# A change to a kernel

A Trainium2 kernel in raw Bass. Each change is traced through the code before it is run; then its result is given, and at the end why.

## The inputs

The reference program's inputs, by name, type and shape:

~~~text
L0_attn_x: float32 [8, 512, 128]
L0_attn_Wq: float32 [128, 128]
L0_attn_bq: float32 [128]
L0_attn_Wk: float32 [128, 128]
L0_attn_bk: float32 [128]
L0_attn_Wv: float32 [128, 128]
L0_attn_bv: float32 [128]
L0_attn_Wo: float32 [128, 128]
L0_attn_bo: float32 [128]
L0_ffn_W1: float32 [8, 128, 512]
L0_ffn_b1: float32 [8, 512]
L0_ffn_W2: float32 [8, 512, 128]
L0_ffn_b2: float32 [8, 128]
L0_ffn_Wr: float32 [128, 8]
L0_ffn_br: float32 [8]
L1_attn_Wq: float32 [128, 128]
L1_attn_Wk: float32 [128, 128]
L1_attn_Wv: float32 [128, 128]
L1_attn_Wo: float32 [128, 128]
L1_ffn_router_w: float32 [16, 128]
L1_ffn_router_b: float32 [16]
L1_ffn_w1: float32 [16, 128, 512]
L1_ffn_b1: float32 [16, 512]
L1_ffn_w2: float32 [16, 512, 128]
L1_ffn_b2: float32 [16, 128]
~~~

## The kernel

This version passes the check below. Parts that the changes do not touch are left out, as marked.

~~~python
from contextlib import ExitStack
import concourse.bass as bass
import numpy as np
from concourse import mybir
ALU = mybir.AluOpType
ACT = mybir.ActivationFunctionType
F32 = mybir.dt.float32
BF16 = mybir.dt.bfloat16
I32 = mybir.dt.int32
U32 = mybir.dt.uint32
AX_X = mybir.AxisListType.X
P = 128
D = 128
BATCHES, SEQ = 8, 512
TOKENS = BATCHES * SEQ
NT = TOKENS // P
GT = SEQ // P
NG = NT // GT
HEADS = 16
HD = D // HEADS
# ... lines 21 to 23 left out
CAPACITY = -(-5 * TOKENS * 2 // (4 * 16))
E0, S0 = 8, 2
E1, S1 = 16, CAPACITY // P
MOE = [dict(E=E0, S=S0, tiles=TOKENS * 2 // (S0 * P) + E0 - 1), dict(E=E1, S=S1, tiles=E1)]
assert CAPACITY == S1 * P
SLOTS = max(m["tiles"] * m["S"] * P for m in MOE)
PAIRS = 2 * TOKENS
REGION = TOKENS + S0 * P
SPARE = MOE[0]["tiles"] * S0 * P - PAIRS
ROW = D + 1
TAG = 65536.0
NEG = -3.0e38
WROW = FC * P + FC * D + FC + D
# ... lines 37 to 45 stand in the diff
def constant_layout():
    at, out = 0, {}
    for name, n in [("ident", P), ("before", P), ("ones", P), ("tokid", NT), ("eoff", E1),
                    ("region", E1), ("jtab", 16), ("tile", MOE[0]["tiles"]),
                    ("tilerow", MOE[0]["tiles"]),
                    ("trash", SLOTS // P), ("blockmask", D), ("headmask", HEADS),
                    ("rope_c", SEQ), ("rope_s", SEQ)]:
# ... lines 53 to 91 left out
def build(nc, x_in, cst_in, w_in, ex0_in, ex1_in, out):
# ... lines 93 to 96 left out
    with ctx:
        def sb(name, shape, dt=F32):
            return ctx.enter_context(nc.sbuf_tensor(name, shape, dt))
        def sem(name):
            return ctx.enter_context(nc.semaphore(name))
        X = sb("X", [P, NT, D])
# ... lines 103 to 109 left out
        XS = sb("XS", [P, 2, GT, D])
        XT = sb("XT", [P, 2, SEQ])
        PS = ctx.enter_context(nc.psum_tensor("PS", [P, 8 * 512], F32))
        def bank(n, a=0, b=512):
            return PS[:, 512 * n + a:512 * n + b]
# ... lines 115 to 117 left out
        def wt(name):
            a, n = WL[name]
            return WT[:, a:a + n]
        ident = cst("ident")
# ... lines 122 to 140 left out
        cv = Carver()
# ... lines 142 to 161 left out
        XP = cv([RING, S1, ROW])
        XPT = cv([PAIR, S1 * P])
        HT = cv([PAIR, FC, S1 * P])
        YS = cv([RING, S1, D])
# ... lines 166 to 179 stand in the diff
        OT = cv([SEQ])
        RD = cv([GT, 4])
        AO = cv([GT, D])
        AT = cv([SEQ])
        cv.at = at_weights
        QF = cv([2, 2, SEQ])
        QT = cv([2, SEQ])
        QR = cv([2, 2, SEQ])
        QP = cv([2, PARTS, 2, SEQ], BF16)
        assert cv.at <= at_main
        cv = Carver()
# ... lines 191 to 195 left out
        LKF = cv([2, GT, D])
        LV = cv([2, GT, D + 1])
        BD = cv([2, D + HEADS])
        LRD = cv([2, GT, HEADS])
        LDN = cv([2, GT, HEADS])
        LAO = cv([2, GT, D])
        LAT = cv([2, SEQ])
        ZERO = sb("ZERO", [P, S0, ROW])
        ones_bf = sb("ones_bf", [P, P], BF16)
        before_bf = sb("before_bf", [P, P], BF16)
# ... lines 206 to 213 stand in the diff
        s_dve, s_pool_chain = sem("dve_step"), sem("pool_step")
        s_var, s_sd = sem("variance_ready"), sem("deviation_ready")
        s_xs, s_tr, s_xt = sem("xs_ready"), sem("xs_transposed"), sem("xt_ready")
# ... lines 217 to 230 left out
        s_comb = sem("group_combined")
        s_out = sem("out_stored")
        s_proj, s_rope, s_rot = sem("projected"), sem("rope_read"), sem("qk_roped")
# ... lines 234 to 242 stand in the diff
        s_av, s_ot = sem("av_done"), sem("av_copied")
        s_tp, s_td = sem("av_transposed"), sem("av_normalised")
        s_ap, s_at, s_op, s_od = sem("ao_transposed"), sem("at_copied"), sem("wo_done"), sem("residual_done")
# ... lines 246 to 288 left out
        def _(sp):
            xs, n = x_in.rearrange("(t p) d -> p t d", p=P), NT // XCHUNKS
            for c in range(XCHUNKS):
                if c == 1:
                    sp.dma_start(CST[:, :], cst_in).then_inc(s_cst, 16)
                    sp.dma_start(WT[:, :], w_in).then_inc(s_wt, 16)
                sp.dma_start(X[:, n * c:n * c + n, :], xs[:, n * c:n * c + n, :]).then_inc(s_x[c], 16)
            sp.wait_ge(s_zero, 1)
            for e in range(E1):
                sp.dma_start(BUFS[1][e * REGION:e * REGION + CAPACITY, :].rearrange("(p r) c -> p r c", p=P),
                             ZERO[:, 0:1, :].to_broadcast((P, S1, ROW))).then_inc(s_cleared, 16)
# ... lines 300 to 307 stand in the diff
                if not (isinstance(i, int) and i == 0):
                    sp.wait_ge(s_comb, i * 2 + (f * NG + u - 1))
                for k in range(2):
                    sp.dma_start(YC[:, u, k], src[:, k, bass.ds(i * (2 * GT) + u * GT, GT), :])\
# ... lines 312 to 316 left out
            def moe(L):
# ... lines 318 to 333 left out
                def load(i, c):
                    tau, r = i * RING + c, c % RING
                    if S == S0:
                        row = sp.value_load(TS[0:1, bass.ds(tau, 1)], min_val=0, max_val=E0 * REGION + SPARE - S0 * P)
                        e = sp.value_load(ET[0:1, bass.ds(tau, 1)], min_val=0, max_val=E0 - 1)
                    else:
                        row, e = tau * REGION, tau
                    if not (isinstance(i, int) and i == 0 and c < RING):
                        sp.wait_ge(s_yc, T0 + tau - (RING - 1))
                    sp.dma_start(XP[:, r, 0:S, :], buf[bass.ds(row, S * P), :]
                                 .rearrange("(j p) c -> p j c", p=P)).then_inc(s_xp[r], 16)
                    sp.dma_start(WE[:, r, :], ex[bass.ds(e, 1)].rearrange("o p n -> p (o n)"))\
                      .then_inc(s_we[r], 16)
# ... lines 347 to 349 left out
                for i in range(0, whole):
                    for c in range(RING):
                        load(i, RING + c)
                for c in range(RING * (whole + 1), tiles):
                    load(0, c)
                for r in range(RING):
                    sp.wait_ge(s_yo[r], scattered0(f + 1, r))
                fetch(L, 0, 0)
                fetch(L, 0, 1)
# ... lines 359 to 417 stand in the diff
                elif kind == ATTN:
                    attention(L)
            L = len(SUBLAYERS) - 1
            res = out.rearrange("(t p) d -> p t d", p=P)
            def deliver(i, u):
                t0 = i * (2 * GT) + u * GT
                sp.wait_ge(s_comb, i * 2 + (NG * ffn_of(L) + u + 1))
                sp.dma_start(res[:, bass.ds(t0, GT), :], X[:, bass.ds(t0, GT), :]).then_inc(s_out, 16)
# ... lines 426 to 431 left out
            sp.wait_ge(s_out, 16 * NG)
        @block.gpsimd
        def _(pool):
# ... lines 435 to 462 left out
            def attention(L):
                pool.wait_ge(s_comb, NG * (ffn_of(L) - 1) + 1)
                pool.memset(QS[64:STACK], 0.0).then_inc(s_fill, 1)
                pool.memset(KS[64:STACK], 1.0).then_inc(s_fill, 1)
                pool.wait_ge(s_fill, 2)
                for i in range(0, NG // 2):
                    for u in range(2):
                        pool.wait_ge(s_rope, i * 8 + (4 * u + 4))
                        pool.tensor_tensor(QF[:, u], QF[:, u], QT[:, :, :], ALU.add).then_inc(s_rot, 1)
                        pool.wait_ge(s_hi, i * 2 + u + 1)
# ... lines 473 to 488 stand in the diff
                elif kind == ATTN:
                    attention(L)
        @block.scalar
        def _(act):
            def deviation(L, i=None, u=0):
                if i is None and not fused(L):
# ... lines 495 to 500 left out
            def transposed_group(L, i, u):
                act.wait_ge(s_tr, i * 2 + (NG * L + u + 1))
                act.activation(XT[:, u, :], bank(u), ACT.Copy).then_inc(s_xt, 1)
            def moe(L):
# ... lines 505 to 511 left out
                def rows(i, u, more=True):
# ... lines 513 to 541 left out
            def attention(L):
                deviation(L)
                def ahead(i, u):
                    deviation(L, i, u)
                    transposed_group(L, i, u)
                def split(i, u):
                    act.wait_ge(s_rot, i * 2 + (u + 1))
                    if not (isinstance(i, int) and i == 0):
                        act.wait_ge(s_qd[u], i * STORES)
                    act.activation(QP[:, u, 0], QF[:, u], ACT.Copy).then_inc(s_hi, 1)
                    act.wait_ge(s_r1, i * 2 + (u + 1))
                    act.activation(QP[:, u, 1], QR[:, u], ACT.Copy).then_inc(s_mid, 1)
                def step(i):
                    ahead(i, 1)
                    split(i, 0)
                    ahead(i + 1, 0)
                    split(i, 1)
                ahead(0, 0)
                step(0)
                for i in range(1, NG // 2 - 1):
                    step(i)
# ... lines 563 to 610 stand in the diff
                    n = i * 2 + (u + 1)
                    act.wait_ge(s_lq, n)
                    act.activation(LQE[:, u], bank(4), ACT.Exp).then_inc(s_lqe, 1)
                    act.wait_ge(s_lk, n)
                    if not (isinstance(i, int) and i == 0):
                        act.wait_ge(s_kv, n - 2)
                    act.activation(LV[:, u, :, 0:D],
                                   PS[:, 1024:2048].rearrange("p (a b) -> p a b", a=GT)[:, :, D:2 * D],
                                   ACT.Copy).then_inc(s_lv, 1)
# ... lines 620 to 622 left out
                def back(i, u):
                    n = i * 2 + (u + 1)
                    act.wait_ge(s_la, n)
                    act.activation(LAT[:, u], bank(7), ACT.Copy).then_inc(s_lat, 1)
# ... lines 627 to 650 left out
        def _(pe):
            pe.wait_ge(s_cst, 16)
            pe.wait_ge(s_wt, 16)
            def transpose_group(L, i, u):
                pe.wait_ge(s_xs, i * 2 + (NG * L + u + 1))
                for j in range(GT):
                    mm = pe.transpose(bank(u, P * j, P * j + P), XS[:, u, j, :], ident)
                mm.then_inc(s_tr, 1)
            def moe(L):
# ... lines 660 to 664 left out
                def logits(i, u):
# ... lines 666 to 668 left out
                    for j in range(GT):
                        mm = pe.matmul(bank(2 + u, E * j, E * j + E), XT[:, u, P * j:P * j + P], wr,
# ... lines 671 to 683 left out
                def step(i, u):
                    ranks(i, u)
                    if not (isinstance(i, int) and i == NG // 2 - 1 and u == 1):
                        logits(i + u, 1 - u)
                    if not (isinstance(i, int) and i == NG // 2 - 1):
                        transpose_group(L, i + 1, u)
# ... lines 690 to 704 left out
                def turn(i, c):
# ... lines 706 to 709 left out
                    for s in range(S):
                        mm = pe.transpose(bank(4, P * s, P * s + P), XP[:, r, s, 0:D], ident)
                    mm.then_inc(s_xpt, 1)
                def hidden(i, c):
# ... lines 714 to 716 left out
                    for q in range(FC):
                        if not (isinstance(i, int) and i == 0 and c == 0 and q < chunks_held(S)):
                            pe.wait_ge(s_g, tau * FC + (T0 * FC + q + 1 - chunks_held(S)))
                        for a in range(0, N, 512):
                            b = min(N, a + 512)
                            mm = pe.matmul(hidden_chunk(S, q)[:, a:b],
                                           WE[:, r, q * P:q * P + P], XPT[:, c % PAIR, a:b], start=True, stop=True)
                        mm.then_inc(s_h, 1)
                def outputs(i, c):
# ... lines 726 to 729 left out
                    for s in range(S):
                        for q in range(FC):
                            mm = pe.matmul(PS[:, 3072 + P * s:3072 + P * s + P], HT[:, c % PAIR, q, P * s:P * s + P],
# ... lines 733 to 738 left out
                def steps(i):
                    for c in range(1, RING + 1):
                        turn(i, c + 1)
                        hidden(i, c)
                        outputs(i, c - 1)
# ... lines 744 to 752 left out
            def attention(L):
                def front(i, u):
                    pe.wait_ge(s_xt, i * 2 + (NG * L + u + 1))
                    first = isinstance(i, int) and i == 0 and u == 0
                    for n, w in enumerate(("wq", "wqr", "wk", "wkr")):
                        if not first:
                            pe.wait_ge(s_rope, i * 8 + (4 * u + n - 3))
                        pe.matmul(bank(2 + n), wt(w), XT[:, u, :], start=True, stop=True).then_inc(s_proj, 1)
                    if not first:
                        pe.wait_ge(s_va, i * 2 + u)
                    for j in range(GT):
                        mm = pe.matmul(bank(6, P * j, P * j + P), XT[:, u, P * j:P * j + P], wt("wv"),
                                       start=True, stop=True)
                    mm.then_inc(s_proj, 1)
                def step(i):
                    front(i, 0)
                    transpose_group(L, i, 1)
                    front(i, 1)
                    transpose_group(L, i + 1, 0)
                transpose_group(L, 0, 0)
                step(0)
                for i in range(1, NG // 2 - 1):
                    step(i)
                front(NG // 2 - 1, 0)
# ... lines 777 to 890 stand in the diff
                    transpose_group(L, i, u)
                def f2(i, u):
                    n = i * 2 + (u + 1)
                    pe.wait_ge(s_xt, n + NG * L)
                    pe.matmul(bank(4), wt("lq"), XT[:, u, :], start=True, stop=True).then_inc(s_lq, 1)
                def f3(i, u):
# ... lines 897 to 900 left out
                    for j in range(GT):
                        mm = pe.matmul(KVb[:, j, :], XT[:, u, P * j:P * j + P], wt("lkv"), start=True, stop=True)
                    mm.then_inc(s_lk, 1)
                def b1(i, u):
# ... lines 905 to 908 left out
                    for j in range(GT):
                        mm = pe.matmul(bank(4, 0, D + 1), LKF[:, u, j, :], LV[:, u, j, :],
                                       start=(j == 0), stop=(j == GT - 1))
                    mm.then_inc(s_kv, 1)
                def b2(i, u):
                    n = i * 2 + (u + 1)
                    pe.wait_ge(s_bd, n)
                    for j in range(GT):
                        mm = pe.matmul(PS[:, 2560 + 256 * j:2560 + 256 * j + D + HEADS],
                                       LQF[:, u, P * j:P * j + P], BD[:, u, :], start=True, stop=True)
                    mm.then_inc(s_ln, 1)
                def b3(i, u):
                    n = i * 2 + (u + 1)
                    pe.wait_ge(s_lao, n)
                    for j in range(GT):
                        mm = pe.transpose(bank(7, P * j, P * j + P), LAO[:, u, j, :], ident)
                    mm.then_inc(s_la, 1)
                def b4(i, u):
                    n = i * 2 + (u + 1)
                    pe.wait_ge(s_lat, n)
                    for j in range(GT):
                        mm = pe.matmul(bank(7, P * j, P * j + P), LAT[:, u, P * j:P * j + P], wt("lo"),
# ... lines 931 to 968 left out
        def _(dve):
            chain = Chain(dve, s_dve)
            def group_stats(t0):
                for j in range(GT):
                    ins = dve.bn_stats(BST[:, bass.ds(t0 + j, 1), :].rearrange("p a b -> p (a b)"),
                                       X[:, bass.ds(t0 + j, 1), :].rearrange("p a b -> p (a b)"))
                return ins
# ... lines 976 to 1198 left out
            def attention(L):
# ... lines 1200 to 1205 left out
                def rope(i, u):
# ... lines 1207 to 1219 left out
                    dve.tensor_tensor(VA[:, bass.ds(i * (2 * GT) + GT * u, GT), :, 0:HD],
                                      bank(6).rearrange("p (t h d) -> p t h d", t=GT, h=HEADS),
                                      wt("bv").rearrange("p (h d) -> p h d", h=HEADS).unsqueeze(1)
                                      .to_broadcast((P, GT, HEADS, HD)), ALU.add).then_inc(s_va, 1)
                def step(i, u, i2, u2):
                    arrive(L, i2, u2, chain)
                    rope(i, u)
                    scale(L, i2, u2, chain)
                    norm(i2, u2)
# ... lines 1229 to 1232 left out
                chain(dve.memset(VA[:, :, :, HD:HD + 1], 1.0))
                step(0, 0, 0, 1)
                step(0, 1, 1, 0)
                for i in range(1, last):
                    step(i, 0, i, 1)
                    step(i, 1, i + 1, 0)
                step(last, 0, last, 1)
# ... lines 1240 to 1291 stand in the diff
                def f1(i, u):
                    if isinstance(i, int) and i == 0:
                        normalise(L, i, u)
                    else:
                        normalise(L, i, u, (s_tr, i * 2 + (NG * L + u - 1)))
                def f2(i, u, steps):
# ... lines 1298 to 1302 left out
                    dve.scalar_tensor_tensor(out=LQF[:, u], in0=bank(4), scalar=0.0, in1=LQM[:, u],
                                             op0=ALU.max, op1=ALU.add).then_inc(s_lqf, 1)
# ... lines 1305 to 1326 left out
                def b4(i, u, steps):
# ... lines 1328 to 1330 left out
                    xb = X[:, bass.ds(t0, GT), :]
# ... lines 1332 to 1361 left out
            dve.tensor_copy(before_bf[:, :], cst("before"))
            chain(dve.tensor_copy(ones_bf[:, :], cst("ones")))
            for L, kind in enumerate(SUBLAYERS):
                finish_stats(L)
                if kind in (FFN0, FFN1):
                    moe(L)
                elif kind == ATTN:
# ... lines 1369 to 1379 stand in the diff
    from concourse.bass_utils import run_bass_kernel_spmd as _run
    a = {k: np.asarray(v) for k, v in inputs.items()}
    turned = (np.arange(D) // HD) * HD + (np.arange(D) + HD // 2) % HD
# ... lines 1383 to 1421 left out
~~~

## The check

Each version is built for the chip and then run in the instruction-level simulator with its race detector on. The run must end, and the outputs must be finite and agree with the reference within bounds. A version can fail by a data race, a semaphore race, a deadlock, NaN or inf, wrong values, a read of memory that it has not written, or a refusal by the build. The simulator fills memory that was never written with NaN and refuses most reads of bytes that still belong to an earlier tile. The race detector takes semaphore waits and drains, with what follows from them, as order. Queue order serves between TensorE's matmuls and transposes, except in the row-tile case below; on another engine it does not order a compute instruction's write after an earlier compute instruction's read, whatever the distance. It also counts as data races, when nothing orders them, two engines on one PSUM bank and 32-partition quadrant, reads included; two matmuls from different row tiles of one tiling mode into one bank and quadrant; and two Pool instructions in which different Q7 cores both read or both write the same 16 partitions, the cores being counted from each operand's start partition. A wait on an engine's compute instruction covers its earlier compute instructions. Most reads of SBUF or PSUM bytes last written under another tensor's name are refused, padding included.

## Change 1, to the kernel above

~~~diff
--- before.py
+++ after.py
@@ -37,9 +37,15 @@
 FFN0, ATTN, FFN1, LINATTN = range(4)
 SUBLAYERS = [FFN0, ATTN, FFN0, FFN1, LINATTN, FFN1]
 PARTS = 3
-QK_ROWS = PARTS * PARTS * HD
+PRODUCTS = PARTS * PARTS
+QK_ROWS = PRODUCTS * HD
 STACK = 96
 M_ROW = QK_ROWS
+HALF = 64
+GROUPS = NG * 4
+QK_RING = 4
+HI_RING = 3
+AHEAD = 2
 XCHUNKS = 4
 RING = 4
 PAIR = 2
@@ -166,14 +172,15 @@
         IDF = cv([RING, 3, S1])
         ID = cv([RING, S1], U32)
         cv = Carver()
-        QS = cv([2, HEADS, SEQ], BF16)
-        KS = cv([2, HEADS, SEQ], BF16)
+        QS = cv([QK_RING, 4, SEQ], BF16)
+        KS = cv([QK_RING, 4, SEQ], BF16)
+        QH = cv([HI_RING, 2, SEQ], BF16)
+        KH = cv([HI_RING, 2, SEQ], BF16)
         at_weights = cv.at
         PT = cv([2, 4, GT, SEQ])
         at_main = cv.at
         VA = cv([NT, HEADS, HD + 1])
-        VB = cv([2, GT, HEADS, HD + 1])
-        MX = cv([HEADS, GT])
+        MX = cv([2, 4, GT])
         NMB = cv([4 * GT], BF16)
         NMF = cv([2, 4 * GT])
         NMT = cv([P], BF16)
@@ -206,8 +213,7 @@
         BUFS = [nc.dram_tensor("dispatched0", (E0 * REGION + SPARE, ROW), F32).ap(),
                 nc.dram_tensor("dispatched1", (E1 * REGION, ROW), F32).ap()]
         YK = nc.dram_tensor("expert_out", (PAIRS + SLOTS, D), F32).ap()
-        QKD = nc.dram_tensor("qk_parts", (BATCHES, 2, 2 * PARTS - 1, P, SEQ), BF16).ap()
-        ZD = nc.dram_tensor("zero_rows", (2, 4 * SEQ), BF16).ap()
+        QKD = nc.dram_tensor("qk_parts", (BATCHES, 2, PARTS, P, SEQ), BF16).ap()
         s_x = [sem(f"x_loaded{c}") for c in range(XCHUNKS)]
         s_cst, s_wt = sem("cst_loaded"), sem("weights_loaded")
         s_zero, s_cleared = sem("zeros_made"), sem("scratch_cleared")
@@ -234,9 +240,9 @@
         s_hi, s_r1, s_mid, s_lo = sem("hi_part"), sem("rest1"), sem("mid_part"), sem("lo_part")
         s_qd = [sem(f"qk_parts_stored{u}") for u in range(2)]
         s_va, s_fill = sem("v_copied"), sem("stack_filled")
-        s_vb = sem("v_batch_copied")
-        s_st = [[sem(f"stack_in{u}{g}") for g in range(4)] for u in range(2)]
-        s_nmi = [sem(f"max_rows_in{g}") for g in range(4)]
+        s_st = [sem(f"stack_in{r}") for r in range(QK_RING)]
+        s_hi_in = [sem(f"upper_stack_in{r}") for r in range(HI_RING)]
+        s_nmi = [sem(f"max_rows_in{r}") for r in range(QK_RING)]
         s_e, s_exp = sem("scores_done"), sem("exp_done")
         s_m, s_mr = sem("max_scores_done"), sem("max_done")
         s_nmf, s_nmp, s_nmt = sem("negmax_ready"), sem("negmax_transposed"), sem("negmax_copied")
@@ -300,8 +306,6 @@
             for a in range(E0 * REGION, E0 * REGION + SPARE, S0 * P):
                 sp.dma_start(BUFS[0][a:a + S0 * P, :].rearrange("(p r) c -> p r c", p=P),
                              ZERO[:, :, :]).then_inc(s_cleared, 16)
-            sp.dma_start(ZD.rearrange("a b -> (a b)").rearrange("(a b) -> a b", a=8),
-                         ZERO.rearrange("p a b -> p (a b)")[0:8, 0:256].bitcast(BF16)).then_inc(s_cleared, 16)
             def fetch(L, i, u):
                 f = ffn_of(L)
                 src = YK[0:PAIRS, :].rearrange("(k t p) c -> p k t c", k=2, p=P)
@@ -359,59 +363,56 @@
                 if L + 1 < len(SUBLAYERS) and not fused(L + 1):
                     fetches(L)
             def attention(L):
-                def store(b, u):
+                def store(b):
                     sp.wait_ge(s_lo, b + 1)
-                    for w, a, n in ((0, 0, PARTS), (1, 0, PARTS), (1, PARTS, PARTS - 1)):
-                        sp.dma_start(QKD[bass.ds(b, 1), w, a:a + n].rearrange("o a r t -> r (o a) t"),
-                                     QP[:, u, 0:n, w, :]).then_inc(s_qd[u], 16)
-                def load(b, par, g):
-                    hs = slice(4 * g, 4 * g + 4)
+                    u = b % 2
+                    for w in range(2):
+                        sp.dma_start(QKD[b, w].rearrange("a r t -> r a t"), QP[:, u, :, w, :]).then_inc(s_qd[u], 16)
+                def load(G):
+                    b, g, r, z = G // 4, G % 4, G % QK_RING, G % HI_RING
+                    q, k = [QKD[b, w].rearrange("a (d h) t -> (a d) (h t)", h=HEADS) for w in range(2)]
+                    own = slice(4 * g * SEQ, 4 * (g + 1) * SEQ)
+                    upper = slice((4 * g + 2) * SEQ, 4 * (g + 1) * SEQ)
                     n = PARTS * HD
-                    q, k = [QKD[bass.ds(b, 1), w].rearrange("o a (d h) t -> (o a d) (h t)", h=HEADS)
-                            [:, 4 * g * SEQ:4 * (g + 1) * SEQ] for w in range(2)]
-                    for turn in range(PARTS):
-                        sp.dma_start(QS[turn * n:turn * n + n, par, hs, :].rearrange("r h t -> r (h t)"),
-                                     q[0:n]).then_inc(s_st[par][g], 16)
-                        sp.dma_start(KS[turn * n:turn * n + n, par, hs, :].rearrange("r h t -> r (h t)"),
-                                     k[turn * HD:turn * HD + n]).then_inc(s_st[par][g], 16)
-                    sp.dma_start(QS[M_ROW:M_ROW + 2, par, hs, :],
-                                 ZD.rearrange("a (h t) -> a h t", h=4)).then_inc(s_st[par][g], 16)
-                pieces = [(b, g) for b in range(2) for g in range(4)]
+                    def again(rows, times):
+                        return rows.unsqueeze(0).to_broadcast((times, rows.shape[0], rows.shape[1]))
+                    if G >= HI_RING:
+                        sp.wait_ge(s_m, 8 * (G - HI_RING) + 8)
+                    if G >= QK_RING:
+                        sp.wait_ge(s_e, 16 * (G - QK_RING) + 16)
+                    sp.dma_start(QS[0:QK_ROWS, r].rearrange("r h t -> r (h t)"), again(q[0:n, own], PARTS))\
+                      .then_inc(s_st[r], 16)
+                    sp.dma_start(QH[HALF:HALF + 2 * n, z].rearrange("r h t -> r (h t)"), again(q[0:n, upper], 2))\
+                      .then_inc(s_hi_in[z], 16)
+                    sp.dma_start(QH[HALF + 2 * n:P, z].rearrange("r h t -> r (h t)"), q[0:HALF - 2 * n, upper])\
+                      .then_inc(s_hi_in[z], 16)
+                    for part in range(PARTS):
+                        rows, times = k[HD * part:HD * part + HD], min(PARTS, (HALF - n * part) // HD)
+                        sp.dma_start(KS[n * part:n * part + n, r].rearrange("r h t -> r (h t)"),
+                                     again(rows[:, own], PARTS)).then_inc(s_st[r], 16)
+                        sp.dma_start(KH[HALF + n * part:HALF + n * part + HD * times, z].rearrange("r h t -> r (h t)"),
+                                     again(rows[:, upper], times)).then_inc(s_hi_in[z], 16)
                 sp.wait_ge(s_fill, 2)
                 for n in range(NG):
                     if n + 2 < NG:
                         fetch(L - 1, n // 2 + 1, n % 2)
-                    store(n, n % 2)
-                    for b, g in pieces[:0 if n < 2 else 2]:
-                        if g == 0:
-                            sp.wait_ge(s_qd[b], STORES * (n // 2 + (n % 2 >= b)))
-                        load(b, b, g)
-                        pieces.remove((b, g))
-                sp.wait_ge(s_qd[0], STORES * NG // 2)
-                sp.wait_ge(s_qd[1], STORES * NG // 2)
-                def iteration(i, par, lo, hi):
-                    for g in range(4):
-                        gg = g - 1 if g else 3
-                        has = (i >= 0 if g == 0 else i + 1 < NG) if lo else True
-                        if has and not (lo and g == 0 and i >= NG):
-                            bb = i if g == 0 else i + 1
-                            pp = par if g == 0 else 1 - par
-                            sp.wait_ge(s_nmt, bb * 4 + gg + 1)
-                            for k in range(2):
-                                sp.dma_start(
-                                    QS[M_ROW + k:M_ROW + k + 1, pp, 4 * gg:4 * gg + 4, :]
-                                    .rearrange("o h (a t) -> o (h a) t", t=P),
-                                    NMT[16 * k:16 * k + 16, :]).then_inc(s_nmi[gg], 16)
-                        if (not lo) or (0 <= i and i + 2 < NG):
-                            sp.wait_ge(s_e, i * 64 + 16 * g + 16)
-                            load(i + 2, par, g)
-                iteration(-1, 1, True, True)
-                iteration(0, 0, True, True)
-                for i in range(0, (LOOP_HI - 3) // 2):
-                    iteration(i * 2 + 1, 1, False, False)
-                    iteration(i * 2 + 2, 0, False, False)
-                for i in range(LOOP_HI - 2, NG + 1):
-                    iteration(i, i % 2, True, True)
+                    store(n)
+                    if n == 2:
+                        sp.wait_ge(s_qd[0], STORES)
+                        for G in range(HI_RING):
+                            load(G)
+                for G in range(-1, GROUPS):
+                    H = G + 3
+                    if HI_RING <= H < GROUPS:
+                        if H % 4 == 0:
+                            sp.wait_ge(s_qd[H // 4 % 2], STORES * (H // 8 + 1))
+                        load(H)
+                    if G + 1 < GROUPS:
+                        r = (G + 1) % QK_RING
+                        sp.wait_ge(s_nmt, G + 2)
+                        for k in range(2):
+                            sp.dma_start(QS[M_ROW + k:M_ROW + k + 1, r].rearrange("o h (a t) -> o (h a) t", t=P),
+                                         NMT[16 * k:16 * k + 16, :]).then_inc(s_nmi[r], 16)
             for L, kind in enumerate(SUBLAYERS):
                 if kind in (FFN0, FFN1):
                     moe(L)
@@ -473,16 +474,6 @@
                         pool.tensor_tensor(QR[:, u], QF[:, u], QP[:, u, 0], ALU.subtract).then_inc(s_r1, 1)
                         pool.wait_ge(s_mid, i * 2 + u + 1)
                         pool.tensor_tensor(QP[:, u, 2], QR[:, u], QP[:, u, 1], ALU.subtract).then_inc(s_lo, 1)
-                def values(i, par, wait):
-                    if wait:
-                        pool.wait_ge(s_av, i * 4)
-                    pool.tensor_copy(VB[:, 1 - par], VA[:, bass.ds(i * GT + GT, GT)]).then_inc(s_vb, 1)
-                pool.wait_ge(s_va, NG)
-                values(-1, 1, False)
-                values(0, 0, False)
-                for i in range(0, (LOOP_HI - 1) // 2):
-                    values(i * 2 + 1, 1, True)
-                    values(i * 2 + 2, 0, True)
             for L, kind in enumerate(SUBLAYERS):
                 if kind in (FFN0, FFN1):
                     moe(L)
@@ -563,48 +554,36 @@
                 ahead(NG // 2 - 1, 1)
                 split(NG // 2 - 1, 0)
                 split(NG // 2 - 1, 1)
-                def iteration(i, par, peeled):
-                    has_m = not peeled or i + 1 < NG
-                    has_e = not peeled or 0 <= i < NG
-                    for s in range(HEADS):
-                        g, j = s // 4, s % 4
-                        if has_e:
-                            exp(i, par, s, 0)
-                            exp(i, par, s, 1)
-                        if j == 0 and (not peeled or 0 <= 4 * i + g - 2 < 4 * NG):
-                            G = i * 4 + (g - 2)
-                            act.wait_ge(s_av, G + 1)
-                            if not (peeled and 4 * i + g - 2 == 0):
-                                act.wait_ge(s_tp, G)
-                            act.activation(OT[:, :], bank(6), ACT.Copy).then_inc(s_ot, 1)
-                        if j == 3:
-                            b, gg = (i, 3) if g == 0 else (i + 1, g - 1)
-                            if not peeled or (0 <= b < NG):
-                                act.wait_ge(s_nmp, b * 4 + gg + 1)
-                                if not (peeled and b == 0 and gg == 0):
-                                    bb, g2 = (b, gg - 1) if gg else (b - 1, 3)
-                                    act.wait_ge(s_nmi[g2], bb * 32 + 32)
-                                act.activation(NMT[0:32, :], bank(7, 0, P)[0:32, :], ACT.Copy).then_inc(s_nmt, 1)
-                        if s == 8 and (not peeled or 0 <= i - 1 < NG):
-                            act.wait_ge(s_ap, i)
-                            act.activation(AT[:, :], bank(7), ACT.Copy).then_inc(s_at, 1)
-                        if has_e:
-                            exp(i, par, s, 2)
-                            exp(i, par, s, 3)
-                def exp(i, par, s, k):
-                    g, j = s // 4, s % 4
-                    act.wait_ge(s_e, i * 64 + (4 * s + k + 1))
-                    if k == 0 and j == 0 and not (isinstance(i, int) and 4 * i + g < 2):
-                        act.wait_ge(s_av, i * 4 + g - 1)
-                    act.activation(PT[:, g % 2, j, k, :], bank(4 + k % 2),
+                def exp(G, j, k):
+                    act.wait_ge(s_e, 16 * G + 4 * j + k + 1)
+                    if k == 0 and j == 0 and G >= 2:
+                        act.wait_ge(s_av, G - 1)
+                    act.activation(PT[:, G % 2, j, k, :], bank(4 + k % 2),
                                    ACT.Exp, scale=float(1.0 / np.sqrt(HD))).then_inc(s_exp, 1)
-                iteration(-1, 1, True)
-                iteration(0, 0, True)
-                for i in range(0, (LOOP_HI - 1) // 2):
-                    iteration(i * 2 + 1, 1, False)
-                    iteration(i * 2 + 2, 0, False)
-                for i in range(LOOP_HI, NG + 1):
-                    iteration(i, i % 2, True)
+                def step(G, j):
+                    has_e = 0 <= G < GROUPS
+                    if j == 0 and G >= 6 and G % 4 == 2:
+                        act.wait_ge(s_ap, G // 4)
+                        act.activation(AT[:, :], bank(7), ACT.Copy).then_inc(s_at, 1)
+                    if has_e:
+                        exp(G, j, 0)
+                        exp(G, j, 1)
+                    if j == 0 and 0 <= G - 2:
+                        act.wait_ge(s_av, G - 1)
+                        if G > 2:
+                            act.wait_ge(s_tp, G - 2)
+                        act.activation(OT[:, :], bank(6), ACT.Copy).then_inc(s_ot, 1)
+                    if j == 1 and 0 <= G + 1 < GROUPS:
+                        act.wait_ge(s_nmp, G + 2)
+                        if G >= 0:
+                            act.wait_ge(s_nmi[G % QK_RING], 32 * (G // QK_RING + 1))
+                        act.activation(NMT[0:32, :], bank(7, 0, P)[0:32, :], ACT.Copy).then_inc(s_nmt, 1)
+                    if has_e:
+                        exp(G, j, 2)
+                        exp(G, j, 3)
+                for G in range(-AHEAD, GROUPS + 3):
+                    for j in range(4):
+                        step(G, j)
             def linear(L):
                 deviation(L)
                 def front(i, u):
@@ -777,114 +756,96 @@
                 transpose_group(L, NG // 2 - 1, 1)
                 front(NG // 2 - 1, 1)
                 pe.wait_ge(s_va, NG + 1)
-                def iteration(i, par, peeled):
-                    has_m = not peeled or i + 1 < NG
-                    has_e = not peeled or 0 <= i < NG
-                    for s in range(HEADS):
-                        g, j = s // 4, s % 4
-                        if has_e and j == 0:
-                            pe.wait_ge(s_nmi[g], i * 32 + 32)
-                        if has_e:
-                            scores(i, par, s, 0)
-                            scores(i, par, s, 1)
-                        if has_m:
-                            if j == 0:
-                                pe.wait_ge(s_st[1 - par][g], half(i, 1, par) * LOADS)
-                            maxima(i, par, s, 0)
-                        has_w = not peeled or 0 <= 4 * i + g - 1 < 4 * NG
-                        if has_w:
-                            weigh(i, par, g, j, peeled)
-                        if has_e:
-                            scores(i, par, s, 2)
-                            scores(i, par, s, 3)
-                        if has_m:
-                            maxima(i, par, s, 1)
-                        misc(i, par, s, peeled)
-                def half(i, ahead, par):
-                    if isinstance(i, int):
-                        return (i + ahead) // 2 + 1
-                    return HALF[0] + (1 if (par == 1 and ahead == 1) else 0)
-                def scores(i, par, s, k):
-                    if not (isinstance(i, int) and i == 0 and s == 0 and k < 2):
-                        pe.wait_ge(s_exp, i * 64 + (4 * s + k - 1))
-                    pe.matmul(bank(4 + k % 2), KS[0:STACK, par, s, P * k:P * k + P], QS[0:STACK, par, s, :],
+                def scores(G, j, k):
+                    if G > 0 or j > 0 or k >= 2:
+                        pe.wait_ge(s_exp, 16 * G + 4 * j + k - 1)
+                    pe.matmul(bank(4 + k % 2), KS[0:STACK, G % QK_RING, j, P * k:P * k + P], QS[0:STACK, G % QK_RING, j, :],
                               start=True, stop=True).then_inc(s_e, 1)
-                def maxima(i, par, s, w):
-                    if not (isinstance(i, int) and i == -1 and s == 0):
-                        pe.wait_ge(s_mr, i * 32 + (32 + 2 * s + w - 1))
-                    for a in range(2 * w, 2 * w + 2):
-                        mm = pe.matmul(bank(a), QS[0:STACK, 1 - par, s, P * a:P * a + P], KS[0:STACK, 1 - par, s, :],
-                                       start=True, stop=True)
-                    mm.then_inc(s_m, 1)
-                def weigh(i, par, g, k, peeled):
-                    gg = (g - 1) % 4
-                    vpar = par if g else 1 - par
+                def maxima(G, j, w):
+                    n = 2 * j + w
+                    head, a, r, z = n // GT, n % GT, G % QK_RING, G % HI_RING
+                    if 8 * G + n >= 2:
+                        pe.wait_ge(s_mr, 8 * G + n - 1)
+                    pe.matmul(bank(2 * w), QS[0:HALF, r, head, P * a:P * a + P], KS[0:HALF, r, head, :],
+                              start=True, stop=True)
+                    pe.matmul(bank(2 * w + 1), QH[HALF:P, z, head, P * a:P * a + P], KH[HALF:P, z, head, :],
+                              start=True, stop=True).then_inc(s_m, 1)
+                def weigh(G, k):
                     if k == 0:
-                        pe.wait_ge(s_exp, i * 64 + 16 * g)
-                        if not (peeled and 4 * i + g - 1 == 0):
-                            pe.wait_ge(s_ot, i * 4 + g - 1)
-                        if g == 1:
-                            pe.wait_ge(s_vb, i + 1)
+                        pe.wait_ge(s_exp, 16 * G + 16)
+                        if G > 0:
+                            pe.wait_ge(s_ot, G)
                     for j in range(4):
-                        h = 4 * gg + j
-                        mm = pe.matmul(bank(6)[32 * j:32 * j + HD + 1, :], VB[:, vpar, k, h, :],
-                                       PT[:, gg % 2, j, k, :], start=(k == 0), stop=(k == GT - 1))
+                        mm = pe.matmul(bank(6)[32 * j:32 * j + HD + 1, :], VA[:, G // 4 * GT + k, G % 4 * 4 + j, :],
+                                       PT[:, G % 2, j, k, :], start=(k == 0), stop=(k == GT - 1))
                     if k == GT - 1:
                         mm.then_inc(s_av, 1)
-                def misc(i, par, s, peeled):
-                    g, j = s // 4, s % 4
-                    def earlier(what, n):
-                        n_int = n if isinstance(n, int) else None
-                        if n_int is None or n_int > 0:
-                            pe.wait_ge(what, n)
-                    def clamp(n, top):
-                        return max(0, min(n, top)) if isinstance(n, int) else n
-                    if j == 1:
-                        if peeled and not 0 <= 4 * i + g - 2 < 4 * NG:
-                            return
-                        G = i * 4 + (g - 2)
-                        earlier(s_nmt, clamp(i * 4 + g + 3, 4 * NG))
-                        earlier(s_td, G)
-                        if g == 2:
-                            earlier(s_at, clamp(i, NG))
-                        if g == 3:
-                            earlier(s_od, clamp(i, NG))
-                        pe.wait_ge(s_ot, G + 1)
-                        for a in range(GT):
-                            mm = pe.transpose(bank(7, P * a, P * a + P), OT[:, P * a:P * a + P], ident)
-                        mm.then_inc(s_tp, 1)
-                    if j == 2:
-                        b, gg = (i, 3) if g == 0 else (i + 1, g - 1)
-                        if peeled and not 0 <= b < NG:
-                            return
-                        earlier(s_td, clamp(i * 4 + (g - 1), 4 * NG))
-                        earlier(s_nmt, b * 4 + gg)
-                        pe.wait_ge(s_nmf, b * 4 + gg + 1)
-                        pe.transpose(bank(7, 0, P)[0:32, :], NMF.rearrange("p a b -> p (a b)"), ident)\
-                            .then_inc(s_nmp, 1)
-                    if s in (7, 11) and (not peeled or 0 <= i - 1 < NG):
-                        earlier(s_nmt, clamp(i * 4 + g + 4, 4 * NG))
-                        earlier(s_td, clamp(i * 4 + (g - 1), 4 * NG))
-                        if s == 7:
-                            for a in range(GT):
-                                mm = pe.transpose(bank(7, P * a, P * a + P), AO[:, a, :], ident)
-                            mm.then_inc(s_ap, 1)
+                def negmax(G):
+                    pe.wait_ge(s_nmf, G + 1)
+                    pe.transpose(bank(7, 0, P)[0:32, :], NMF.rearrange("p a b -> p (a b)"), ident)\
+                        .then_inc(s_nmp, 1)
+                def turn_values(G):
+                    pe.wait_ge(s_ot, G + 1)
+                    for a in range(GT):
+                        mm = pe.transpose(bank(7, P * a, P * a + P), OT[:, P * a:P * a + P], ident)
+                    mm.then_inc(s_tp, 1)
+                def turn_out(b):
+                    pe.wait_ge(s_td, 4 * b + 4)
+                    for a in range(GT):
+                        mm = pe.transpose(bank(7, P * a, P * a + P), AO[:, a, :], ident)
+                    mm.then_inc(s_ap, 1)
+                def project(b):
+                    pe.wait_ge(s_at, b + 1)
+                    for a in range(GT):
+                        mm = pe.matmul(bank(7, P * a, P * a + P), AT[:, P * a:P * a + P], wt("wo"),
+                                       start=True, stop=True)
+                    mm.then_inc(s_op, 1)
+                def step(G, j):
+                    b, g = G // 4, G % 4
+                    has_e, has_m, has_w = 0 <= G < GROUPS, G + AHEAD < GROUPS, 0 <= G - 1 < GROUPS
+                    if has_e:
+                        if j == 0:
+                            pe.wait_ge(s_nmi[G % QK_RING], 32 * (G // QK_RING + 1))
+                        scores(G, j, 0)
+                        scores(G, j, 1)
+                    if has_m:
+                        H = G + AHEAD
+                        if j == 0:
+                            pe.wait_ge(s_st[H % QK_RING], LOADS * (H // QK_RING + 1))
+                            pe.wait_ge(s_hi_in[H % HI_RING], HI_LOADS * (H // HI_RING + 1))
+                        maxima(H, j, 0)
+                    if has_w:
+                        weigh(G - 1, j)
+                    if has_m:
+                        maxima(G + AHEAD, j, 1)
+                    if has_e:
+                        scores(G, j, 2)
+                        scores(G, j, 3)
+                    if j == 0 and 0 <= G + 1 < GROUPS:
+                        if G >= 2:
+                            pe.wait_ge(s_td, G - 2)
+                        if g == 2 and b >= 1:
+                            pe.wait_ge(s_at, b)
+                        if g == 3 and b >= 1:
+                            pe.wait_ge(s_od, b)
+                        negmax(G + 1)
+                    if j == 1 and 0 <= G - 2 < GROUPS:
+                        if G + 1 < GROUPS:
+                            pe.wait_ge(s_nmt, G + 2)
                         else:
-                            pe.wait_ge(s_at, i)
-                            for a in range(GT):
-                                mm = pe.matmul(bank(7, P * a, P * a + P), AT[:, P * a:P * a + P], wt("wo"),
-                                               start=True, stop=True)
-                            mm.then_inc(s_op, 1)
-                HALF = [0]
-                iteration(-1, 1, True)
-                iteration(0, 0, True)
-                for i in range(0, (LOOP_HI - 1) // 2):
-                    HALF[0] = i + 1
-                    iteration(i * 2 + 1, 1, False)
-                    HALF[0] = i + 2
-                    iteration(i * 2 + 2, 0, False)
-                for i in range(LOOP_HI, NG + 1):
-                    iteration(i, i % 2, True)
+                            pe.wait_ge(s_td, G - 2)
+                        if g == 3 and b >= 1:
+                            pe.wait_ge(s_od, b)
+                        turn_values(G - 2)
+                    if j == 3 and g == 1 and 1 <= b <= NG:
+                        turn_out(b - 1)
+                    if j == 3 and g == 2 and 1 <= b <= NG:
+                        if G - 2 < GROUPS:
+                            pe.wait_ge(s_td, G - 1)
+                        project(b - 1)
+                for G in range(-AHEAD, GROUPS + 3):
+                    for j in range(4):
+                        step(G, j)
             def linear(L):
                 KVb = PS[:, 1024:2048].rearrange("p (a b) -> p a b", a=GT)
                 def f1(i, u):
@@ -1240,52 +1201,54 @@
                 rope(last, 1)
                 dve.wait_ge(s_va, NG)
                 dve.memset(bank(6), 0.0).then_inc(s_va, 1)
-                def iteration(i, par, peeled, steps):
-                    has_m = not peeled or i + 1 < NG
-                    for s in range(HEADS):
-                        g, j = s // 4, s % 4
-                        if j == 2 and (not peeled or 0 <= 4 * i + g - 2 < 4 * NG):
-                            G = i * 4 + (g - 2)
-                            gg = (g - 2) % 4
-                            sums = bank(7).rearrange("p (a h r) -> p a h r", a=GT, h=4)
-                            dve.wait_ge(s_tp, G + 1)
-                            steps(dve.reciprocal(RD[:, :, :], sums[:, :, :, HD]))
-                            if gg == 0 and not (peeled and 4 * i + g - 2 < 4):
-                                dve.wait_ge(s_ap, i)
-                            dve.tensor_tensor(AO.rearrange("p a (h d) -> p a h d", h=HEADS)[:, :, 4 * gg:4 * gg + 4, :],
-                                              sums[:, :, :, 0:HD],
-                                              RD.unsqueeze(3).to_broadcast((P, GT, 4, HD)), ALU.mult)\
-                               .then_inc(s_td, 1)
-                        if s == 12 and (not peeled or 0 <= i - 1 < NG):
-                            dve.wait_ge(s_op, i)
-                            xb = X[:, bass.ds(i * GT - GT, GT), :]
-                            steps(dve.tensor_tensor(xb, bank(7).rearrange("p (a b) -> p a b", a=GT), xb, ALU.add))
-                            dve.tensor_tensor(xb, xb, wt("bo").unsqueeze(1).to_broadcast((P, GT, D)), ALU.add)\
-                               .then_inc(s_od, 1)
-                            dve.wait_ge(s_od, i)
-                            steps(group_stats(i * GT - GT))
-                        if has_m:
-                            for w in range(2):
-                                dve.wait_ge(s_m, i * 32 + (32 + 2 * s + w + 1))
-                                dve.tensor_reduce(MX[:, s, 2 * w:2 * w + 2],
-                                                  PS[:, 1024 * w:1024 * w + 1024].rearrange("p (a b) -> p a b", a=2),
-                                                  AX_X, ALU.max).then_inc(s_mr, 1)
-                            if j == 3:
-                                mx = MX[:, 4 * g:4 * g + 4, :].rearrange("p a b -> p (a b)")
-                                dve.wait_ge(s_mr, i * 32 + (32 + 2 * s + 2))
-                                if not (peeled and i == -1 and g == 0):
-                                    dve.wait_ge(s_nmp, i * 4 + 4 + g)
-                                steps(dve.tensor_scalar(NMB[:, :], mx, -1.0, None, ALU.mult))
-                                steps(dve.tensor_copy(NMF[:, 0, :], NMB[:, :]))
-                                dve.scalar_tensor_tensor(out=NMF[:, 1, :], in0=mx, scalar=-1.0, in1=NMB[:, :],
-                                                         op0=ALU.mult, op1=ALU.subtract).then_inc(s_nmf, 1)
-                iteration(-1, 1, True, chain)
-                iteration(0, 0, True, chain)
-                for i in range(0, (LOOP_HI - 1) // 2):
-                    iteration(i * 2 + 1, 1, False, chain)
-                    iteration(i * 2 + 2, 0, False, chain)
-                for i in range(LOOP_HI, NG + 1):
-                    iteration(i, i % 2, True, chain)
+                def maxima(G, j, w):
+                    n = 2 * j + w
+                    head, a = n // GT, n % GT
+                    dve.wait_ge(s_m, 8 * G + n + 1)
+                    dve.tensor_reduce(MX[:, G % 2, head:4:2, a],
+                                      PS[:, 1024 * w:1024 * w + 1024].rearrange("p (a b) -> p a b", a=2),
+                                      AX_X, ALU.max).then_inc(s_mr, 1)
+                def negmax(G):
+                    mx = MX[:, G % 2].rearrange("p a b -> p (a b)")
+                    dve.wait_ge(s_mr, 8 * G + 8)
+                    if G > 0:
+                        dve.wait_ge(s_nmp, G)
+                    chain(dve.tensor_scalar(NMB[:, :], mx, -1.0, None, ALU.mult))
+                    chain(dve.tensor_copy(NMF[:, 0, :], NMB[:, :]))
+                    dve.scalar_tensor_tensor(out=NMF[:, 1, :], in0=mx, scalar=-1.0, in1=NMB[:, :],
+                                             op0=ALU.mult, op1=ALU.subtract).then_inc(s_nmf, 1)
+                def normalised(G):
+                    gg = G % 4
+                    sums = bank(7).rearrange("p (a h r) -> p a h r", a=GT, h=4)
+                    dve.wait_ge(s_tp, G + 1)
+                    chain(dve.reciprocal(RD[:, :, :], sums[:, :, :, HD]))
+                    if gg == 0 and G >= 4:
+                        dve.wait_ge(s_ap, G // 4)
+                    dve.tensor_tensor(AO.rearrange("p a (h d) -> p a h d", h=HEADS)[:, :, 4 * gg:4 * gg + 4, :],
+                                      sums[:, :, :, 0:HD],
+                                      RD.unsqueeze(3).to_broadcast((P, GT, 4, HD)), ALU.mult)\
+                       .then_inc(s_td, 1)
+                def residual(b):
+                    dve.wait_ge(s_op, b + 1)
+                    xb = X[:, b * GT:b * GT + GT, :]
+                    chain(dve.tensor_tensor(xb, bank(7).rearrange("p (a b) -> p a b", a=GT), xb, ALU.add))
+                    dve.tensor_tensor(xb, xb, wt("bo").unsqueeze(1).to_broadcast((P, GT, D)), ALU.add)\
+                       .then_inc(s_od, 1)
+                    dve.wait_ge(s_od, b + 1)
+                    chain(group_stats(b * GT))
+                for G in range(-AHEAD, GROUPS + 3):
+                    b, g = G // 4, G % 4
+                    for j in range(4):
+                        if G + AHEAD < GROUPS:
+                            maxima(G + AHEAD, j, 0)
+                        if j == 2 and 0 <= G - 2 < GROUPS:
+                            normalised(G - 2)
+                        if G + AHEAD < GROUPS:
+                            maxima(G + AHEAD, j, 1)
+                        if j == 3 and G + AHEAD < GROUPS:
+                            negmax(G + AHEAD)
+                        if j == 3 and g == 2 and 1 <= b <= NG:
+                            residual(b - 1)
                 dve.wait_ge(s_od, NG)
             def linear(L):
                 KVb = PS[:, 1024:2048].rearrange("p (a b) -> p a b", a=GT)
@@ -1369,11 +1332,11 @@
                     attention(L)
                 else:
                     linear(L)
-CLEARED = 16 * (E1 + SPARE // (S0 * P) + 1)
-LOOP_HI = NG - 1
-STORES = 16 * 3
+CLEARED = 16 * (E1 + SPARE // (S0 * P))
+STORES = 16 * 2
 FUSED = (ATTN, FFN1)
-LOADS = 16 * (2 * PARTS + 1)
+LOADS = 16 * (1 + PARTS)
+HI_LOADS = 16 * (2 + PARTS)
 def kernel(**inputs):
     import concourse.bacc as _bacc
     from concourse import mybir as _mybir
~~~

### Trace

1. The hunks, in order.
   - Constants: HALF = 64, GROUPS = 32, QK_RING = 4, HI_RING = 3, AHEAD = 2.
   - Carver: QS and KS become 4-slot rings, QH and KH are new, VB goes, MX is [2, 4, GT].
   - DRAM: QKD keeps three parts, and ZD goes.
   - Semaphores: s_st per slot, s_hi_in new, s_nmi per slot, s_vb gone.
   - sp: ZD clear gone; `store`, `load` and the group loop rewritten.
   - pool: the VB copies go.
   - scalar: `exp` and `step` over G = -2..34.
   - TensorE: `maxima` in two row halves; `negmax`, `turn_values`, `turn_out`, `project`.
   - vector: the same work by group.
   - Tail: STORES = 32, LOADS = 64, HI_LOADS = 80, CLEARED less one 16.

2. Space and overlay. QS and KS take 4·4·512·2 = 16 KiB each, QH and KH 6 KiB each: 44 KiB against 64 KiB before. PT starts at `at_weights`, and so does QF (`cv.at = at_weights`). Offsets from there: QF 0–8 KiB, QT 8–12, QR 12–20, QP 20–32. PT[0] is 4·4·512·4 = 32 KiB, so it covers all four; PT[0, 2, 2] begins at 20 KiB, the first byte of QP. The PT writes must follow the last QP reads; step 8 takes that up.

3. Stack contents. n = 24. QS rows 0–71 hold hi, mid, lo three times; KS holds each part three times: 72 products. Rows 72 and 73 take the negated maximum; the Pool memsets leave QS 74–95 zero and KS 72–95 one. QH rows 64–111 are two copies and 112–127 `q[0:16]`. For KH, `times` is 3, 3, 2, giving 64–87, 88–111, 112–127. Every row read is written. The halves omit only eight lo·lo products, which alters the shift but not the softmax ratio. DMA counts are 1 + 3 = 4 and 2 + 3 = 5, so LOADS and HI_LOADS agree.

4. Ring reuse. `load(4)` runs at G = 1 and waits s_m ≥ 16 (maxima of group 1) and s_e ≥ 16 (scores of group 0). That frees QH slot 1 and QS slot 0. `load(31)` waits s_m ≥ 232 and s_e ≥ 448, freeing slots 28 % 3 = 1 and 27 % 4 = 3. The QS row-72 writes follow that load's s_e wait on sp. Does the DRAM read follow its store? For b = 0, `sp.wait_ge(s_qd[0], STORES)`; for b = 1, H = 4 waits s_qd[1] ≥ 32; for b = 7, H = 28 waits 128. Each read is covered.

5. PSUM. `maxima` writes bank 2w from rows 0–63 and bank 2w+1 from rows 64–127, so two row tiles never share a bank; reuse waits s_mr ≥ 8G+n-1, the reduce two units earlier. The reduce writes heads `head:4:2`, matching own head `head` and upper head `head+2`. Bank 7: at G = 6, `negmax(7)` waits s_td ≥ 4 and s_at ≥ 1; at G = 7, `negmax(8)` waits s_od ≥ 1. Each earlier reader is included. MX[G % 2] is rewritten two groups later, after s_nmp ≥ G+1 shows that NMF of G was consumed, which follows its MX reads.

6. Startup progress. TensorE at G = -2 does maxima of group 0, vector finishes `negmax(0)`, TensorE at G = -1 transposes it, and scalar at G = -1, j = 1 copies NMT (s_nmt = 1). sp then sends both rows and s_nmi[0] reaches 32. `scores(0, 0, 0)` proceeds. At G = 1, `weigh(0)` waits s_exp ≥ 16 and scalar has all sixteen; no cycle appears.

7. The last trips. `range(-AHEAD, GROUPS + 3)` ends at G = 34. Projection of b = 7 is at TensorE G = 34, and vector's `residual(7)` is at G = 34 too. What does scalar do at G = 34, j = 0? It copies AT on s_ap ≥ 8, then meets `if j == 0 and 0 <= G - 2:` with no upper bound, so it executes `act.wait_ge(s_av, G - 1)`, a wait for 33. `weigh` runs only for `0 <= G - 1 < GROUPS`, one increment a group, 32 in all. No printed line raises s_av further. Scalar stops there, and the next sublayer needs scalar: a certain hang, at the end of attention.

8. The QP overlay at G = 0. Removed with the old sp loop are `sp.wait_ge(s_qd[0], STORES * NG // 2)` and the same for s_qd[1]. Which waits on the stores of batches 6 and 7 remain? `split` at i = 3 waits s_qd[u] ≥ 96, covering batches 0–5. The wait for 128 on s_qd[0] comes at H = 24 (sp's G = 21), and on s_qd[1] at H = 28 (G = 25).
   - Writer: `exp(0, 2, 2)` onward writes PT[0, 2, 2..3] and PT[0, 3, *], the bytes of QP.
   - Reader: `QKD[b, w]` ← `QP[:, u, :, w, :]` for b = 6 and 7.
   - Path to the writer: s_lo = 8, stores issued, s_nmt, the two NMT DMAs, s_nmi[0] = 32, scores, s_e, exp. It contains the issue of the stores but no completion.

9. Does anything else close it? The NMT DMAs are later on the same sp queue, but the Trainium skill's page on DMA bandwidth and descriptors states that completion is not FIFO per issuing engine, so s_nmi says nothing of s_qd. TensorE's `pe.wait_ge(s_va, NG + 1)` counts vector work only. Pool's reads of QF, QR and QP are covered through s_lo; only the DMA reads stay open. The scalar lines between the last `split` and the group loop are printed and hold no s_qd wait.

10. Other places. VA replaces VB as stationary operand, written by vector under s_va before TensorE's wait. CLEARED loses 16 with the ZD DMA. `store(2)` increments s_qd[0] only after `split(1, 0)` saw the first 32, so the wait at n == 2 is not ambiguous.

11. Weighing. Two faults stand. The unordered pair of QP store reads and PT writes is present on every run and is met at group 0. The wait for s_av ≥ 33 is certain too but comes some thirty groups later, and would be the visible failure if the detector took the sp queue as completion order. The forecast is a data race first, with a hang behind it.

Verdict before the run: it fails with a data race (chance of passing: 3 in 100).

### Result

The version deadlocked.

~~~text
DeadlockException: Deadlock detected!
simulate(): machine quiescent with 52 timeline(s) still parked — deadlock:
  core 0 I-11918: parked on SemWait { wait: SyncWait { sync_type: semaphore, id: 112, ant_name: Some("xs_ready"), wait_mode: sem_ge_imm, wait_value: Some(17), wait_reg: None }, receive_overhead_ns: 29 }
  core 0 I-17422: parked on SemWait { wait: SyncWait { sync_type: semaphore, id: 111, ant_name: Some("deviation_ready"), wait_mode: sem_ge_imm, wait_value: Some(17), wait_reg: None }, receive_overhead_ns: 7 }
~~~

## Trying a fix

Step 7 found it: scalar stays at s_av ≥ 33 after 32 increments. Both printed waits for 17, xs_ready (8·2+1) and deviation_ready, belong to sublayer 2; the other 50 are cut. The patch also restores the s_qd waits of step 8, which the message does not show.

~~~diff
--- before.py
+++ after.py
@@ -402,4 +402,6 @@
                         for G in range(HI_RING):
                             load(G)
+                sp.wait_ge(s_qd[0], STORES * NG // 2)
+                sp.wait_ge(s_qd[1], STORES * NG // 2)
                 for G in range(-1, GROUPS):
                     H = G + 3
@@ -569,5 +571,5 @@
                         exp(G, j, 0)
                         exp(G, j, 1)
-                    if j == 0 and 0 <= G - 2:
+                    if j == 0 and 0 <= G - 2 < GROUPS:
                         act.wait_ge(s_av, G - 1)
                         if G > 2:
~~~

With the bound, the last OT copy is at G = 33 and waits s_av ≥ 32, which weigh supplies; G = 34 only copies AT. The two sp waits ask for 128 each, four stores of 32, all issued before the loop, so they end and put the QP reads before PT. They add no semaphore or space. A race that the deadlock hid elsewhere, or a fault in a later sublayer, is the remaining risk. Chance of passing: 85 in 100.

The patched version passed the check.

The run confirms that the bound and the two waits together pass the check; the patched version was not run on a chip. The bound alone cures the reported wait. The `s_qd` waits likely add more order than needed, and were not tested alone: the first `NMT` rows now wait for all `QP` stores. That the `deviation_ready` wait belongs to sublayer 2 is a guess at left-out lines. No other printed place needs mending.

## Why change 1 failed

The rule comes from the code: a wait above the total of all increments never ends, so the value that a wait asks for must not pass the total that its producer adds. A chip would hang too. Before the change, scalar's copy in the peeled iterations was guarded by `0 <= 4 * i + g - 2 < 4 * NG`, bounded on both sides; the rewritten guard lost the upper bound while the loop kept its drain trips.

The trace in hindsight. Step 7 found the real cause, with the right numbers; the ranking in step 11 put it second, behind a race that did not appear.

The weak step is 9, where it concludes that "only the DMA reads stay open". Its premise, that completion is not FIFO per issuing engine, holds. The hazard, though, is the stores' read of `QP`, and within one queue of one DMA engine a later packet's write comes after an earlier packet's read. The `NMT` DMAs follow on the same sp queue and have 16 source partitions and 16 destination runs, so by the rule on the Trainium skill's page on DMA bandwidth and descriptors they likely use all 16 engines. Then `s_nmi[0] >= 32`, which TensorE awaits before `scores(0, 0, 0)`, covers the stores' reads. How the build splits the DMA is not printed. Step 11 carries the same conclusion on when it says that the unordered pair "is present on every run".

The patched version puts the `s_qd` waits back, so its pass does not decide this point, and it settles nothing about a chip.

To carry over. When a loop is extended past the last group to drain a pipeline, compare every wait's value on its final trips with the total increments, on both bounds of the guard. Before calling a DMA's source overwrite unordered, check whether a later full-count DMA on the same queue and engines already shows that its reads are done.
